# A change to a kernel

A Trainium2 kernel in raw Bass. Each change is traced through the code before it is run; then its result is given, and at the end why.

## The inputs

From the reference program:

~~~python
kernel_name = 'mk_xattn_ffn_d2_seqx_r8_d917f8'
~~~

The reference program's inputs, by name, type and shape:

~~~text
x: float32 [32, 128, 128]
ctx_1024: float32 [32, 77, 128]
mask_SxS2_bk1: bool [128, 77]
mask_BxS2_bf0: bool [32, 77]
L0_xattn_Wq: float32 [128, 128]
L0_xattn_bq: float32 [128]
L0_xattn_Wk: float32 [128, 128]
L0_xattn_bk: float32 [128]
L0_xattn_Wv: float32 [128, 128]
L0_xattn_bv: float32 [128]
L0_xattn_Wo: float32 [128, 128]
L0_xattn_bo: float32 [128]
L0_ffn_Wg: float32 [8, 128]
L0_ffn_W1: float32 [8, 128, 512]
L0_ffn_W2: float32 [8, 512, 128]
L1_xattn_q_w: float32 [128, 128]
L1_xattn_q_b: float32 [128]
L1_xattn_k_w: float32 [128, 128]
L1_xattn_k_b: float32 [128]
L1_xattn_v_w: float32 [128, 128]
L1_xattn_v_b: float32 [128]
L1_xattn_o_w: float32 [128, 128]
L1_xattn_o_b: float32 [128]
L1_ffn_gate_w: float32 [8, 128]
L1_ffn_gate_b: float32 [8]
L1_ffn_w1: float32 [8, 128, 176]
L1_ffn_b1: float32 [8, 176]
L1_ffn_w3: float32 [8, 128, 176]
L1_ffn_b3: float32 [8, 176]
L1_ffn_w2: float32 [8, 176, 128]
L1_ffn_b2: float32 [8, 128]
L1_ffn_sw1: float32 [128, 176]
L1_ffn_sb1: float32 [176]
L1_ffn_sw3: float32 [128, 176]
L1_ffn_sb3: float32 [176]
L1_ffn_sw2: float32 [176, 128]
L1_ffn_sb2: float32 [128]
~~~

## The kernel

This version passes the check below. Parts that the changes do not touch are left out, as marked.

~~~python
from contextlib import ExitStack
import numpy as np
import concourse.bass as bass
from concourse import mybir
F32 = mybir.dt.float32
BF16 = mybir.dt.bfloat16
U8 = mybir.dt.uint8
U32 = mybir.dt.uint32
ALU = mybir.AluOpType
ACT = mybir.ActivationFunctionType
AX = mybir.AxisListType
B, T, D = 32, 128, 128
TK = 77
H, DH = 16, 8
G, J = 4, 4
# ... lines 16 to 19 left out
GK = J * TK
# ... lines 21 to 36 left out
def shape_constants():
# ... lines 38 to 41 left out
    q, k = np.arange(T)[:, None], np.arange(TK)[None, :]
    c[:, C_BAND:C_BAND + TK] = np.where((k < q - WINDOW) | (k > q), MASKED, 0.0)
# ... lines 44 to 53 left out
    return c
GROUPS_AT = (
    ((0, 4, 0), (4, 4, 4), (8, 4, 8), (12, 4, 12), (16, 4, 0), (20, 2, 4), (22, 2, 6), (24, 2, 8), (26, 2, 10), (28, 4, 12)),
# ... lines 57 to 78 stand in the diff
    return [g for g, (b0, size, _) in enumerate(groups) if b0 <= n < b0 + size][0]
def ring_slot(groups, n):
    b0, _, at = groups[group_of(groups, n)]
    return at + n - b0
def tenant_before(groups, g):
    _, size, at = groups[g]
    for h in range(g - 1, -1, -1):
        if groups[h][2] < at + size and at < groups[h][2] + groups[h][1]:
            return h
    return None
def in_lane(groups, g):
    return sum(size for i, (_, size, _) in enumerate(groups) if i % LANES == g % LANES and i <= g)
# ... lines 91 to 94 left out
def normed_rows(k):
    if k >= B:
        return {B: [B - 4, B - 3], B + 1: [B - 2, B - 1]}.get(k, [])
# ... lines 98 to 108 stand in the diff
    def __init__(self, sem):
        self.sem, self.n = sem, 0
# ... lines 111 to 118 left out
def attention(nc, st, layer, w):
    rope = layer == 1
    groups = GROUPS_AT[layer]
    START = -6 if rope else -4
    ctx, sh = st["ctx"], st["shared"]
    def sb(name, shape, dt=F32):
        return ctx.enter_context(nc.sbuf_tensor(f"{name}_{layer}", shape, dt))
    def sem(name):
        return ctx.enter_context(nc.semaphore(f"{name}_{layer}"))
# ... lines 128 to 130 left out
    W = sb("W", [128, len(names), 128])
    cols = sb("cols", [128, len(names)])
    wt = {n: W[:, i, :] for i, n in enumerate(names)}
    bias = {n: cols[:, i:i + 1] for i, n in enumerate(names)}
    bv = sb("bv", [128, 128])
    bo = st["parts"][:, NBE + layer * D:NBE + (layer + 1) * D]
    kT, vs, pr, pT, ctxT = sh["kT"], sh["vs"], sh["pr"], sh["pT"], sh["ctxT"]
# ... lines 138 to 146 left out
    if rope:
        yc = swap[:, 0:1024].rearrange("p (j k s d) -> p j k s d", j=2, k=2, s=2)
        qcos, qsin = (swap[:, at:at + 2 * T].rearrange("p (s t) -> p s t", s=2) for at in (1024, 1280))
        lg = swap[:, 1536:1664].rearrange("p (g b e) -> p g b e", g=2, b=8)
        shift, prob = (swap[:, at:at + 64].rearrange("p (b e) -> p b e", b=8) for at in (1664, 1728))
        best, total, rtotal = (swap[:, at:at + 8] for at in (1792, 1800, 1808))
        gb = sb("gb", [128, E])
        bandb = sb("bandb", [128, TK], BF16)
    else:
# ... lines 156 to 158 left out
        bias_qk = sb("bias_qk", [128, 2, TK], BF16)
        am8 = sb("am8", [128, TK], U8)
        negA = sb("negA", [128, TK])
        amT8 = sb("amT8", [TK, 128], U8)
        keepA = sb("keepA", [TK, 128])
        padT8 = sb("padT8", [TK, B], U8)
        keepP = sb("keepP", [TK, B])
# ... lines 166 to 168 left out
    S, ptp, M0, M1 = sh["S"], sh["ptp"], sh["M0"], sh["M1"]
    OT, O = M0[:, 0:2 * T], M0[:, 2 * T:4 * T]
    Y, Qp, Qrp, lgp, rankp = M1[:, 0:T], M1[:, T:2 * T], M1[:, 2 * T:3 * T], M1[:, 384:384 + 2 * E], M1[:, 400:400 + 9 * E]
    consts_in = sem("consts_in")
    ctx_in = None if rope else [sem(f"ctx_in{i}") for i in range(2)]
    masks_set = sem("masks_set")
# ... lines 175 to 183 left out
    rows_ready = sem("rows_ready")
# ... lines 185 to 187 left out
    products_taken = sem("products_taken")
# ... lines 189 to 205 left out
    scattered = st["scattered"][layer]
# ... lines 207 to 210 left out
        x_taken = sem("x_taken")
        q_set = sem("q_set")
# ... lines 213 to 219 stand in the diff
    def wait(eng, s, value):
        if value > 0:
# ... lines 222 to 224 left out
    def fill_up(eng, experts):
        eng.wait_ge(st["maps_ready"], layer + 1)
        for e in experts:
            count = 128 * (1 if e < E - 1 else 1 + PAST)
            first = nc.s_assert_within(eng.value_load(st["fill"][0:1, e:e + 1]), 0, (e + 1) * REGION - 128,
                                       skip_runtime_bounds_check_because="a region has room for all the tokens")
            eng.dma_start(rows[bass.ds(first, count), :], st["filling"][e * 128:e * 128 + count, :]).then_inc(filled, 16)
    def k_chunk(c):
        return slice(c * KB * TK, min(B, (c + 1) * KB) * TK)
    def k_banks(c):
        n = (min(B, (c + 1) * KB) - c * KB) * TK
# ... lines 236 to 238 left out
    def sync(sp):
# ... lines 240 to 244 left out
        def store_shared(n):
            sp.wait_ge(rows_ready, n + 1)
            sp.dma_start(rows[SHARED + n * 128:SHARED + (n + 1) * 128, 0:D], out_rows[:, ring_slot(groups, n), 0, 0:D])\
                .then_inc(shared_out[group_of(groups, n) % LANES], 16)
        if rope:
# ... lines 250 to 264 stand in the diff
            sp.wait_ge(st["consts_in"], st["n_consts"])
            sp.dma_start(st["parts_dram"].rearrange("k (p n) -> p k n", p=NBP), st["bias_parts"][:, :, :])\
                .then_inc(st["bias_out"], 16)
            sp.wait_ge(st["bias_out"], 16)
            sp.dma_start(st["parts"][0:3, :], st["parts_dram"]).then_inc(st["bias_in"], 16)
# ... lines 270 to 276 stand in the diff
                    store_shared(n)
                yield k
    def rows_stored(eng, g):
        eng.wait_ge(shared_out[g % LANES], 16 * in_lane(groups, g))
    def rows_in_place(sp):
        if rope:
            fill_up(sp, range(E))
        else:
            fill_up(sp, range(E - 1, E // 2 - 1, -1))
        for g in range(len(groups) - LANES, len(groups)):
# ... lines 287 to 292 stand in the diff
        sp.dma_start(bv[:, :], w["bv"].partition_broadcast(128)).then_inc(consts_in, 16)
        sp.dma_start(gb[:, :], w["gb"].partition_broadcast(128)).then_inc(consts_in, 16)
    def gpsimd(pool):
        steps = Steps(pool_step)
        zero = st["zero"]
        if not rope:
            nc.gpsimd.memset(mv[:, :, :, :], 1.0).then_inc(mv_set, 1)
# ... lines 300 to 304 left out
            nc.gpsimd.memset(out_rows[:, :, :, :], 0.0).then_inc(mv_set, 1)
            nc.gpsimd.memset(onesb[:, :], 1.0).then_inc(mv_set, 1)
            pool.wait_ge(mv_set, 3)
        pool.wait_ge(consts_in, n_const)
        pool.wait_ge(st["consts_in"], st["n_consts"])
        if rope:
            nc.gpsimd.tensor_copy(bandb[:, :], cst[:, C_BAND:C_BAND + TK]).then_inc(masks_set, 1)
        def norms(k):
            t = (k + 4) // 2
            pool.wait_ge(mv_ready, t + 1)
            wait(pool, rstd_ready, t)
            means = mv[:, t % 2, :, 0]
            steps.mark(nc.gpsimd.tensor_tensor(negm[:, :], zero[:, 0:4].bitcast(F32), means, ALU.subtract))
            steps.then(pool, nc.gpsimd.tensor_tensor(vare[:, :], mv[:, t % 2, :, 1], cst[:, C_EPS:C_EPS + 4], ALU.add))
            steps.then(pool, nc.gpsimd.tensor_tensor(rstd[:, t % 2, :], vare[:, :], cst[:, C_HALF:C_HALF + 4], ALU.pow))
            nc.gpsimd.tensor_tensor(nmr[:, t % 2, :], negm[:, :], rstd[:, t % 2, :], ALU.mult).then_inc(rstd_ready, 1)
        def keys(n):
            pool.wait_ge(k_turned, n // KB + 1)
            wait(pool, s_ready, n - 1)
            if not rope:
                pool.wait_ge(masks_set, 1)
                steps.mark(nc.gpsimd.tensor_tensor(
                    bias_qk[:, n % 2, :], negA[:, :], negP[:, n * TK:(n + 1) * TK], ALU.add))
            nc.gpsimd.tensor_tensor(
                kexp[:, n % 2, :, :], kT[:, n * TK:(n + 1) * TK].unsqueeze(1).broadcast_to([128, J, TK]),
                cst[:, C_HM:C_HM + J].unsqueeze(2).broadcast_to([128, J, TK]), ALU.mult).then_inc(kexp_ready, 1)
        def padded_values(n):
# ... lines 332 to 334 left out
            for i in range(2):
                last = nc.gpsimd.tensor_tensor(
                    own[:, :, 2 * 16 * i:2 * 16 * i + DH],
                    vs[:, n, i * 64:(i + 1) * 64].rearrange("k (b d) -> k b d", d=DH),
                    bv[0:TK, i * 64:(i + 1) * 64].rearrange("k (b d) -> k b d", d=DH), ALU.add)
# ... lines 340 to 346 left out
        def turn_queries(n):
            pool.wait_ge(products_taken, n + 1)
            nc.gpsimd.tensor_tensor(qT[:, n % 2, :], qcos[:, n % 2, :], qsin[:, n % 2, :], ALU.add).then_inc(q_set, 1)
        def index(g):
            b0, size, at = groups[g]
            pool.wait_ge(rows_ready, b0 + size)
            h = tenant_before(groups, g)
            if h is not None:
                pool.wait_ge(scattered[h % LANES], 32 * in_lane(groups, h))
            nc.gpsimd.tensor_tensor(out_rows[:, at:at + size, :, D:D + 1].bitcast(U32), st["dest"][:, b0:b0 + size, :].unsqueeze(3),
                                    zero[:, 0:1].unsqueeze(1).unsqueeze(1).broadcast_to([128, size, 2, 1]), ALU.add)\
                .then_inc(idx_set, 1)
        def scatter(n):
            g = group_of(groups, n)
            if n == groups[g][0]:
                index(g)
                pool.wait_ge(pos_ready, g + 1)
                pool.wait_ge(idx_set, g + 1)
            for k in range(2):
# ... lines 366 to 378 stand in the diff
                turn_queries(k + 1)
            if live(k + 2):
                keys(k + 2)
            for n in sends.get(k, ()):
                scatter(n)
            yield k
    def k_copy(act, c):
        act.wait_ge(k_ready, c + 1)
# ... lines 387 to 389 left out
    def v_copy(act, c):
        act.wait_ge(v_ready, c + 1)
        nc.scalar.activation(vs[:, c * VB:(c + 1) * VB, :], ptp[c % 2][0:TK, :, :], ACT.Copy).then_inc(v_copied, 1)
    def early_copies(act, what, c0, c1, first_fill):
        if (what, c0) == ("k", 0):
            act.wait_ge(consts_in, n_const)
        if what == "fill":
# ... lines 397 to 402 left out
    def scalar(act):
        def normalised(n):
# ... lines 405 to 408 left out
            at = n % 2
            nc.scalar.activation(xn[:, n % 2, :], row(n), ACT.Identity, bias=nmr[:, j % 2, at:at + 1],
                                 scale=rstd[:, j % 2, at:at + 1]).then_inc(xn_ready, 1)
        def router_rows(n):
            p = n // 2
            act.wait_ge(rstd_ready, p + 5)
            g = group_of(groups, n)
            h = tenant_before(groups, g)
            if h is not None:
                act.wait_ge(scattered[h % LANES], 32 * in_lane(groups, h))
                if rope:
                    act.wait_ge(shared_out[h % LANES], 16 * in_lane(groups, h))
            at = 2 + n % 2
            nc.scalar.activation(out_rows[:, ring_slot(groups, n), :, 0:D], row(n).unsqueeze(1).broadcast_to([128, 2, D]), ACT.Identity,
                                 bias=nmr[:, p % 2, at:at + 1], scale=rstd[:, p % 2, at:at + 1]).then_inc(rows_ready, 1)
        def turned_copy(k):
            act.wait_ge(turned_ready, k + 3)
            more = turned_rows(k)
            first = 0 if live(k - 2) else T if live(k + 2) else 2 * T
            end = (2 + len(more)) * T if more else 2 * T if live(k + 2) else T
            nc.scalar.activation(turned[:, first:end], M1[:, first:end], ACT.Copy).then_inc(turned_copied, 1)
        def exps(n, r):
            act.wait_ge(pt_ready, n * G + (r + 1))
            nc.scalar.activation(pT[:, r, :, :], ptp[r % 2][0:TK, :, :], ACT.Exp, scale=SCALE).then_inc(exp_done, 1)
# ... lines 433 to 435 left out
        def second_exp(g):
            size = groups[g][1]
            act.wait_ge(shift_ready, g + 1)
            nc.scalar.activation(gap[:, 1, 0:size], gap[:, 0, 0:size], ACT.Exp).then_inc(prob_ready, 1)
        def router_exp(g):
# ... lines 441 to 458 stand in the diff
            if not rope and -4 <= k < 0:
                v_copy(act, 2 * k + 8)
# ... lines 461 to 465 left out
            for n in normed_rows(k):
                router_rows(n)
# ... lines 468 to 473 stand in the diff
        n = min(B, (c + 1) * KB) - c * KB
        tab = [cst[:, at:at + TK].unsqueeze(1).broadcast_to([128, n, TK]) for at in (C_COS, C_SIN)]
        kc, kr = (t[:, k_chunk(c)] for t in (kT, ks))
        if part == 0:
            dve.wait_ge(k_copied, c + 1)
            turns.mark(nc.vector.tensor_tensor(kc.rearrange("p (b k) -> p b k", k=TK), kc.rearrange("p (b k) -> p b k", k=TK),
                                               tab[0], ALU.mult))
        elif part == 1:
            turns.mark(nc.vector.tensor_tensor(kr.rearrange("p (b k) -> p b k", k=TK), kr.rearrange("p (b k) -> p b k", k=TK),
# ... lines 483 to 486 left out
    def vector(dve):
        steps = Steps(dve_step)
        V = nc.vector
        dve.wait_ge(st["consts_in"], st["n_consts"])
        def do(ins):
            steps.then(dve, ins)
        def norm_stats(k):
# ... lines 494 to 500 left out
            if live(2 * p):
                dve.wait_ge(products_taken, k + 2)
            for at, n in of:
                last = V.bn_stats(stats[:, at, :], row(n))
            do(last)
            for at, n in of:
                last = V.bn_aggr(mv[:, t % 2, at, :], stats[:, at, :])
# ... lines 508 to 512 left out
        def take_logits(n, at):
            g = group_of(groups, n)
            logits = lgp[:, at * E:(at + 1) * E]
            if rope:
                return V.tensor_copy(lg[:, g % 2, n - groups[g][0], :], logits)
            do(V.max(topv[:, n, :], logits))
            return V.max_index(topi[:, n, :], topv[:, n, :], logits)
        def shift_logits(g):
            size = groups[g][1]
            logits = lg[:, g % 2, 0:size, :]
            do(V.tensor_reduce(best[:, 0:size], logits, AX.X, ALU.max))
            V.tensor_tensor(shift[:, 0:size, :], logits, over_e(best[:, 0:size], size), ALU.subtract).then_inc(shift_ready, 1)
        def softmax_logits(g):
            size = groups[g][1]
            pg, kg = prob[:, 0:size, :], key[:, g % 2, 0:size, :]
            dve.wait_ge(prob_ready, g + 1)
            do(V.tensor_reduce(total[:, 0:size], pg, AX.X, ALU.add))
            do(V.reciprocal(rtotal[:, 0:size], total[:, 0:size]))
            do(V.tensor_tensor(pg, pg, over_e(rtotal[:, 0:size], size), ALU.mult))
            do(V.tensor_tensor(kg, pg, over_b(gb[:, :], size), ALU.add))
        def choose(g):
            b0, size, at = groups[g]
            if rope:
                for b in range(size):
                    last = V.max(topv[:, b0 + b, :], key[:, g % 2, b, :])
                do(last)
                for b in range(size):
                    last = V.max_index(topi[:, b0 + b, :], topv[:, b0 + b, :], key[:, g % 2, b, :])
                do(last)
            do(V.tensor_copy(picked[:, :, 0:size], topi[:, b0:b0 + size, 0:2].rearrange("p b k -> p k b")))
            chosen = oh[:, :, 0:size, :]
            do(V.tensor_tensor(chosen, cst[:, C_SLOT:C_SLOT + E].unsqueeze(1).unsqueeze(1).broadcast_to([128, 2, size, E]),
                               picked[:, :, 0:size].unsqueeze(3).broadcast_to([128, 2, size, E]), ALU.is_equal))
            V.tensor_tensor(both[:, 0:size, :], oh[:, 0, 0:size, :], oh[:, 1, 0:size, :], ALU.add).then_inc(both_ready, 1)
            if not rope:
                V.tensor_tensor(gap[:, 0, 0:size], topv[:, b0:b0 + size, 1], topv[:, b0:b0 + size, 0], ALU.subtract).then_inc(shift_ready, 1)
            if rope:
                do(V.tensor_tensor(posk[:, :, 0:size, :], chosen, prob[:, 0:size, :].unsqueeze(1).broadcast_to([128, 2, size, E]), ALU.mult))
                do(V.tensor_reduce(out_rows[:, at:at + size, :, D + 1].rearrange("p b k -> p k b"), posk[:, :, 0:size, :],
                                   AX.X, ALU.add))
        def place_reads(g):
            size = groups[g][1]
# ... lines 555 to 557 left out
        def place(g, taken):
            b0, size, at = groups[g]
            if not rope:
                first, second = (out_rows[:, at:at + size, c, D + 1] for c in range(2))
                dve.wait_ge(prob_ready, g + 1)
                do(V.tensor_scalar(gap[:, 0, 0:size], gap[:, 1, 0:size], 1.0, None, ALU.add))
                do(V.reciprocal(first, gap[:, 0, 0:size]))
                V.tensor_tensor(second, gap[:, 1, 0:size], first, ALU.mult)
            dve.wait_ge(products_taken, taken)
            do(V.tensor_tensor(posk[:, :, 0:size, :], oh[:, :, 0:size, :],
                               pos[:, 0:size, :].unsqueeze(1).broadcast_to([128, 2, size, E]), ALU.mult))
            do(V.tensor_reduce(posf[:, :, 0:size], posk[:, :, 0:size, :], AX.X, ALU.add))
# ... lines 570 to 589 stand in the diff
            V.scalar_tensor_tensor(qcos[:, n % 2, :], Qp, bias["q"], cst[:, C_COS:C_COS + T], ALU.add, ALU.mult)
            return V.scalar_tensor_tensor(qsin[:, n % 2, :], Qrp, bias["qr"], cst[:, C_SIN:C_SIN + T], ALU.add, ALU.mult)
        def take_products(k):
            dve.wait_ge(products_ready, k + 3)
            if live(k - 2):
                last = V.tensor_tensor(row(k - 2), row(k - 2), Y, ALU.add)
            if live(k + 2):
                last = queries(k + 2)
            for at, n in enumerate(turned_rows(k)):
                last = take_logits(n, at)
# ... lines 600 to 606 stand in the diff
            sc = S[:, :, 0:GK].rearrange("p g (j k) -> p g j k", k=TK)
            do(V.tensor_reduce(mx[:, :].rearrange("p (g j) -> p g j", g=G), sc, AX.X, ALU.max))
            V.tensor_tensor(
                pr[:, n % 2, :, :].rearrange("p (g j) k -> p g j k", g=G), sc,
                mx[:, :].rearrange("p (g j) -> p g j", g=G).unsqueeze(3).broadcast_to([128, G, J, TK]),
                ALU.subtract).then_inc(sub_done, 1)
        def normalise(n):
            heads = O.rearrange("p (h c) -> p h c", h=H)
            dve.wait_ge(o_ready, n + 1)
            do(V.reciprocal(rden[:, :], heads[:, :, DH]))
            V.scalar_tensor_tensor(
                an[:, :].rearrange("p (h d) -> p h d", d=DH), heads[:, :, 0:DH],
                1.0 if rope else nz[:, n:n + 1], rden[:, :].unsqueeze(2).broadcast_to([128, H, DH]),
                ALU.mult, ALU.mult).then_inc(norm_done, 1)
        steps.mark(V.tensor_copy(carry[:, 0, :], cst[:, C_FIRST:C_FIRST + E]))
        if not rope:
            steps.mark(V.tensor_copy(beforeb[:, :], cst[:, C_BEFORE:C_BEFORE + 128]))
            dve.wait_ge(mv_set, 3)
        else:
            dve.wait_ge(consts_in, n_const)
        def before_scores(k):
            if k == -4 and not rope:
                bias1, part, rest = st["bias"], st["bias_parts"], st["bias_rest"]
                do(V.tensor_copy(part[:, 0, :], bias1[:, :]))
                do(V.tensor_tensor(rest[:, 0, :], bias1[:, :], part[:, 0, :], ALU.subtract))
# ... lines 632 to 637 stand in the diff
                V.tensor_scalar(keepA[:, :], amT8[:, :], -1.0, 1.0, ALU.mult, ALU.add)
                V.tensor_scalar(keepP[:, :], padT8[:, :], -1.0, 1.0, ALU.mult, ALU.add).then_inc(masks_set, 1)
            if k == -1 and not rope:
                dve.wait_ge(counts_ready, 1)
# ... lines 642 to 665 stand in the diff
        end = carry[:, len(groups) % 2, :]
        do(V.tensor_copy(fill[:, :], end))
        do(V.tensor_tensor(tmap[:, 0, :], end, first, ALU.subtract))
        do(V.tensor_scalar(cu[:, 0, :], tmap[:, 0, :], 127.0, None, ALU.add))
        do(V.tensor_scalar(cu[:, 1, :], cu[:, 0, :], 7, None, ALU.logical_shift_right))
# ... lines 671 to 677 stand in the diff
        def by_expert(a):
            return a.unsqueeze(1).broadcast_to([128, SLOTS, E - 1])
        slot = cst[:, C_SLOT:C_SLOT + SLOTS]
# ... lines 681 to 694 stand in the diff
        moving = ctxT[:, k_chunk(c)]
        banks = k_banks(c)
        last = nc.tensor.matmul(banks[0], wt["k"], moving, start=True, stop=True)
        if rope:
            last = nc.tensor.matmul(banks[1], wt["kr"], moving, start=True, stop=True)
        last.then_inc(k_ready, 1)
    def project_values(pe, c):
        if not rope and c < 2:
            pe.wait_ge(k_copied, KCH)
        wait(pe, v_copied, c - 1)
        for t in range(VB):
            n = c * VB + t
            last = nc.tensor.matmul(ptp[c % 2][0:TK, t, :], ctxT[:, n * TK:(n + 1) * TK], wt["v"], start=True, stop=True)
        last.then_inc(v_ready, 1)
    def early_products(pe, what, c0, c1):
        if (what, c0) == ("k", 0):
            pe.wait_ge(consts_in, n_const)
        for c in range(c0, c1):
            if what == "k":
                project_keys(pe, c)
            else:
                project_values(pe, c)
    def keys_copied(eng):
        eng.wait_ge(k_copied, KCH)
    def tensor(pe):
        def scores(n):
            if rope:
                pe.wait_ge(q_set, n + 1)
            else:
                pe.wait_ge(products_taken, n + 1)
# ... lines 725 to 730 left out
            for g in range(G):
                last = nc.tensor.matmul(S[:, g, 0:GK], identb[:, :], masks.unsqueeze(1).broadcast_to([128, J, TK]),
                                        start=False, stop=True)
            last.then_inc(s_ready, 1)
        def transpose_group(n, r):
            if r == 0:
                pe.wait_ge(sub_done, n + 1)
                if n == 0:
                    pe.wait_ge(v_copied, VCH)
            wait(pe, exp_done, n * G + (r - 1))
            for j in range(J):
                last = nc.tensor.transpose(ptp[r % 2][0:TK, j, :], pr[:, n % 2, r * J + j, :], ident)
            last.then_inc(pt_ready, 1)
        def value_group(n, r):
# ... lines 745 to 749 left out
            for j in range(J):
                at = (s * J + j) * VW + 16 * i
                last = nc.tensor.matmul(OT[32 * j:32 * j + 32, s * T:(s + 1) * T], vm[:, n % 2, at:at + 32], pT[:, r, j, :],
# ... lines 753 to 755 left out
        def turn_output(n):
            pe.wait_ge(ot_copied, n + 1)
            for s in range(2):
                last = nc.tensor.transpose(O[:, s * T:(s + 1) * T], OTs[:, s, :], ident)
            last.then_inc(o_ready, 1)
        def turn_rows(k):
            wait(pe, products_taken, k + 2)
            if live(k - 2):
                pe.wait_ge(norm_done, k - 1)
                last = nc.tensor.transpose(M1[:, 0:T], an[:, :], ident)
            if live(k + 2):
                pe.wait_ge(xn_ready, k + 3)
                last = nc.tensor.transpose(M1[:, T:2 * T], xn[:, k % 2, :], ident)
            for at, n in enumerate(turned_rows(k)):
                pe.wait_ge(rows_ready, n + 1)
                last = nc.tensor.transpose(M1[:, (2 + at) * T:(3 + at) * T], out_rows[:, ring_slot(groups, n), 0, 0:D], ident)
            last.then_inc(turned_ready, 1)
        def ranks(g):
            size = groups[g][1]
# ... lines 775 to 782 left out
        def products(k):
            wait(pe, turned_copied, min(k, B + 2) + 3)
            if k == B + 3:
                pe.wait_ge(products_taken, k + 2)
            if live(k - 2):
                nc.tensor.matmul(Y, aT, wt["o"], start=True, stop=False)
                last = nc.tensor.matmul(Y, st["three"][:, :], bo, start=False, stop=True)
            if live(k + 2):
                last = nc.tensor.matmul(Qp, wt["q"], xT, start=True, stop=True)
                if rope:
                    last = nc.tensor.matmul(Qrp, wt["qr"], xT, start=True, stop=True)
            for at, _ in enumerate(turned_rows(k)):
                last = nc.tensor.matmul(lgp[:, at * E:(at + 1) * E], xrT[at], st["Wg"][layer][:, :], start=True, stop=True)
# ... lines 796 to 816 stand in the diff
                turn_output(k - 2)
                if not rope and k == 2:
                    pe.wait_ge(st["bias_in"], 16)
            if live(k):
                scores(k)
# ... lines 822 to 828 stand in the diff
                transpose_group(a, 3)
                value_group(a, 0)
# ... lines 831 to 846 stand in the diff
    HU = U // 2
    F = F1 if two else F0
# ... lines 849 to 855 left out
    def sem(name):
        return ctx.enter_context(nc.semaphore(f"{name}_e{layer}"))
# ... lines 858 to 866 left out
    S = sh["S"]
# ... lines 868 to 877 left out
    ys_out = st["ys_out"][layer]
# ... lines 879 to 901 left out
    def expert(eng, n):
        i = routed(n)
        if i is None:
# ... lines 905 to 911 left out
    def load(sp, n):
        s, i = n % U, routed(n)
        wait(sp, xsT_ready, n - (U - 1))
        if routed(n - U) is not None:
            wait(sp, xi_copied, noted_before(n - U + 1))
            wait(sp, ys_ready, n - U + 1)
        if i is not None:
            r = nc.s_assert_within(sp.value_load(rowmap[0:1, i:i + 1]), 0, SHARED - 128,
                                   skip_runtime_bounds_check_because="the map's rows are those of its experts' tiles")
# ... lines 921 to 985 left out
    def vector(dve):
# ... lines 987 to 1007 left out
        def add_results(c):
            dve.wait_ge(results_in[c], 32)
            for half in range(2):
                b0 = c * U + half * HU
                dve.wait_ge(ys_ready, slot_of(b0 + HU - 1) + 1)
                xb = x[:, b0:b0 + HU, :]
                steps.then(dve, V.tensor_tensor(xb, xb, yg[:, 0, b0:b0 + HU, :], ALU.add))
                V.tensor_tensor(xb, xb, yg[:, 1, b0:b0 + HU, :], ALU.add).then_inc(x_done, 1)
# ... lines 1016 to 1031 left out
    def tensor(pe):
        pe.wait_ge(st["weights_in"], st["n_weights"])
        pe.wait_ge(st["bias_in"], 16)
        def take(n):
# ... lines 1036 to 1069 left out
        for n in range(NS + late):
            if live(n):
                widen(n, of[n])
            if live(n + 2):
                take(n + 2)
                if two and n + 2 == FIRST:
                    maps_set(pe)
# ... lines 1077 to 1081 left out
            yield n
    return {"load": load, "results_stored": results_stored, "combine": combine if two else None, "gpsimd": gpsimd, "scalar": scalar,
            "vector": vector, "tensor": tensor}
def build(nc, dram):
    with ExitStack() as ctx:
# ... lines 1087 to 1091 left out
        st = {"ctx": ctx, "x": sb("x_res", [128, B, D]), "cst": sb("cst", [128, C_END]), "identb": sb("identb", [128, 128], BF16),
              "Wg": [sb(f"Wg{l}", [128, E]) for l in range(2)],
              "dest": sb("dest", [128, B, 2], U32), "fill": sb("fill", [128, E], I32),
              "out_rows": sb("out_rows", [128, RING, 2, RW]), "onesb": sb("onesb", [128, 128], BF16),
              "beforeb": sb("beforeb", [128, 128], BF16), "mv": sb("mv", [128, 2, 4, 2]), "vm": sb("vm", [TK, 2, 8 * VW]),
              "tiles": sb("tiles", [128, 4, E]), "tiles_u": sb("tiles_u", [128, 2, E], U32), "one": sb("one", [128, E]), "zero": sb("zero", [128, E], U32),
# ... lines 1098 to 1100 left out
        st["ctxT_dram"], st["n_consts"], st["n_weights"] = dram["ctxT"], 16 * 5 + 4, 16 * 4
# ... lines 1102 to 1112 left out
        early = sb("early", [128, B * TK])
        pTb = sb("pT", [128, G * J * T])
        sh = {"kT": sb("kT", [128, B * TK]), "vs": sb("vs", [TK, B, D]), "pr": sb("pr", [128, 2, H, TK]), "ctxT": early,
              "pT": pTb[0:TK, :].rearrange("p (g j t) -> p g j t", g=G, j=J),
# ... lines 1117 to 1119 left out
              "turned": sb("turned", [128, 4 * T]), "qT": sb("qT", [128, 2, T]), "kexp": sb("kexp", [128, 2, J, TK]),
# ... lines 1121 to 1131 left out
        sh["hb"], sh["hm"] = (hw[:, at:at + 2 * F1].rearrange("p (s f) -> p s f", s=2) for at in (0, 2 * F1))
# ... lines 1133 to 1136 left out
        sh["M0"], sh["M1"] = pb("M0", [128, 512]), pb("M1", [128, 512])
# ... lines 1138 to 1141 left out
        for name in ("consts_in", "ident_ready", "weights_in", "maps_ready", "x_out", "bias_split", "bias_out", "bias_in", "h_set"):
# ... lines 1143 to 1150 left out
        names = ("W", "cols", "bv")
        a0 = attention(nc, st, 0, {**{k: dram[f"a0_{k}"] for k in names + ("am", "amT", "pad", "padT")},
                                   "rows": rows[0], "prefetch": prefetch})
        e0 = experts(nc, st, 0, {**w0, "rows": rows[0], "results": results[0]}, a0["maps_set"], a0["x_updated"])
        a1 = attention(nc, st, 1, {**{k: dram[f"a1_{k}"] for k in names}, "gb": dram["e1_gb"], "rows": rows[1],
                                   "results": results[0], "prefetch": []})
        e1 = experts(nc, st, 1, {**w1, "rows": rows[1], "results": results[1]}, a1["maps_set"], a1["x_updated"])
# ... lines 1158 to 1160 left out
        def with_slots(part, slots):
            for k in part:
                for _ in range(SLOTS_AT.get(k, 0)):
                    next(slots)
            run(slots)
# ... lines 1166 to 1171 stand in the diff
                sp.dma_start(st["Wg"][l][:, :], dram[f"e{l}_Wg"]).then_inc(st["consts_in"], 16)
            sp.dma_start(st["bias"][:, :], dram["e1_B"]).then_inc(st["consts_in"], 16)
            sp.dma_start(st["dest"][:, :, :], dram["dest"]).then_inc(st["consts_in"], 16)
            run(a0["sync"](sp))
            a1["early_loads"](sp)
            a0["rows_in_place"](sp)
# ... lines 1178 to 1180 left out
            for k in a1["sync"](sp):
                if k in STORED_AT:
                    a1["rows_stored"](sp, STORED_AT.index(k))
# ... lines 1184 to 1188 left out
            a1["rows_in_place"](sp)
            for g in range(len(GROUPS_AT[1]) - LANES, len(GROUPS_AT[1])):
                a1["rows_stored"](sp, g)
# ... lines 1192 to 1195 left out
        def _(pool):
            nc.gpsimd.memset(st["one"][:, :], 1.0).then_inc(st["consts_in"], 1)
            nc.gpsimd.memset(st["three"][:, :], 1.0).then_inc(st["consts_in"], 1)
            nc.gpsimd.memset(parts[:, :], 0.0).then_inc(st["consts_in"], 1)
            nc.gpsimd.memset(st["zero"][:, :], 0).then_inc(st["consts_in"], 1)
# ... lines 1201 to 1203 left out
            run(a0["gpsimd"](pool))
# ... lines 1205 to 1208 left out
        def _(act):
            for k in a0["scalar"](act):
                for what, c0, c1 in COPIES_AT.get(k, ()):
                    a1["early_copies"](act, what, c0, c1, a0["fill_up"])
# ... lines 1213 to 1215 left out
        def _(dve):
            dve.wait_ge(st["consts_in"], st["n_consts"])
            nc.vector.tensor_copy(st["identb"][:, :], st["cst"][:, C_ID:C_ID + 128]).then_inc(st["ident_ready"], 1)
            run(a0["vector"](dve))
            for n in e0["vector"](dve):
                if 0 <= n - 4 < 3 * KCH:
# ... lines 1222 to 1224 left out
        def _(pe):
            for k in a0["tensor"](pe):
                for what, c0, c1 in FRONT_AT.get(k, ()):
# ... lines 1228 to 1231 left out
def layout(v):
# ... lines 1233 to 1240 left out
    out["ctxT"] = a["ctx_1024"].transpose(2, 0, 1).reshape(D, B * TK)
    q = "L0_xattn_"
    out["a0_W"] = np.stack([a[q + n].T for n in ("Wq", "Wk", "Wv")] + [a[q + "Wo"].T[lanes]], 1)
    out["a0_cols"] = np.stack([a[q + n] for n in ("bq", "bk", "bv", "bo")], 1)
    out["a0_bv"] = a[q + "bv"]
# ... lines 1246 to 1254 left out
    f = {k: np.concatenate([a["L1_ffn_" + k], a["L1_ffn_s" + k][None]]) for k in ("w1", "w3", "b1", "b3", "w2", "b2")}
# ... lines 1256 to 1261 left out
    out["e1_B"] = np.concatenate([np.concatenate([f["b1"], f["b3"]], 1).reshape(-1), a["L0_xattn_bo"], a["L1_xattn_o_b"], rest])
# ... lines 1263 to 1265 left out
def kernel(**inputs):
# ... lines 1267 to 1270 left out
    dram = {k: nc.dram_tensor(f"in_{k}", t.shape, mybir.dt.from_np(t.dtype), kind="ExternalInput").ap()
            for k, t in arrays.items()}
    dram["out"] = nc.dram_tensor("out_x", (B, T, D), F32, kind="ExternalOutput").ap()
# ... lines 1274 to 1276 left out
~~~

## The check

Each version is built for the chip and then run in the instruction-level simulator with its race detector on. The run must end, and the outputs must be finite and agree with the reference within bounds. A version can fail by a data race, a semaphore race, a deadlock, NaN or inf, wrong values, a read of memory that it has not written, or a refusal by the build. The simulator fills memory that was never written with NaN and refuses most reads of bytes that still belong to an earlier tile.

## Change 1, to the kernel above

~~~diff
--- before.py
+++ after.py
@@ -57,22 +57,23 @@
     ((0, 4, 0), (4, 4, 4), (8, 4, 8), (12, 4, 12), (16, 4, 0), (20, 2, 4), (22, 2, 6), (24, 4, 8), (28, 4, 12)))
 RING = 16
 LANES = 4
-SOFTMAX_AT = ((), (9, 13, 17, 21, 25, 27, 29, 32, 34))
-KEYS_AT = ((), (10, 14, 18, 22, 26, 28, 30, 32, 34))
-CHOOSE_AT = ((9, 13, 17, 21, 25, 27, 29, 31, 32, 34), (11, 15, 19, 23, 27, 29, 31, 32, 34))
-RANK_AT = ((10, 14, 18, 22, 26, 28, 30, 32, 33, 35), (12, 16, 20, 24, 28, 30, 32, 33, 35))
+SOFTMAX_AT = ((), (9, 13, 17, 21, 25, 27, 29))
+KEYS_AT = ((), (10, 14, 18, 22, 26, 28, 30))
+CHOOSE_AT = ((9, 13, 17, 21, 25, 27, 29, 31), (11, 15, 19, 23, 27, 29, 31))
+RANK_AT = ((10, 14, 18, 22, 26, 28, 30, 32, 34, 35), (12, 16, 20, 24, 28, 30, 32, 34, 35))
 KB = 6
 KCH = -(-B // KB)
 VB = 4
 VCH = B // VB
 VW = 48
-LAST = 40
+STORED_AT = (19, 23, 25, 27, 31)
 SHARED_FIRST = 18
-STORED_AT = (19, 23, 25, 27, 31)
 FIRST_LOADS_AT = 25
-FRONT_AT = {33: (("k", 0, 2),), 35: (("k", 2, KCH), ("v", 0, VCH))}
-COPIES_AT = {34: (("k", 0, 2),), 35: (("k", 2, KCH), ("fill", 0, 0), ("v", 0, VCH))}
-SLOTS_AT = {33: 3, 34: 4, 35: 2, 40: 1, 41: 1, 42: 1}
+TAIL = ("divide", "turn last but one", "products last but one", "normalise last", "choose last but one", "turn last", "products last",
+        "shift last", "softmax last", "choose last", "rank last", "fills", "tiles", "maps")
+FRONT_AT = {"products last but one": (("k", 0, 1),), "products last": (("k", 1, 2),), "rank last": (("k", 2, KCH), ("v", 0, VCH))}
+COPIES_AT = {"turn last": (("k", 0, 1),), "shift last": (("k", 1, 2),), "rank last": (("k", 2, KCH), ("fill", 0, 0), ("v", 0, VCH))}
+SLOTS_AT = {step: 1 for step in TAIL}
 def live(n):
     return 0 <= n < B
 def group_of(groups, n):
@@ -98,11 +99,11 @@
     return [k - 4] if live(k - 4) else []
 def sent_in(layer):
     plan, queue = {}, []
-    for k in range(LAST):
+    for k in range(B + 4):
         for g, (b0, size, _) in enumerate(GROUPS_AT[layer]):
-            if RANK_AT[layer][g] == (k if k > B else k - 1) or k == B + 1 and RANK_AT[layer][g] == B:
+            if RANK_AT[layer][g] == k - 1 and k <= B + 1 or RANK_AT[layer][g] == k and k > B + 1:
                 queue += range(b0, b0 + size)
-        take = 1 if k < B - 3 else 2 if k <= B else len(queue)
+        take = 1 if k < B - 3 or k == B + 1 else 2 if k <= B else len(queue)
         plan[k], queue = queue[:take], queue[take:]
     return plan
 class Steps:
@@ -213,7 +214,7 @@
     else:
         mv_set, counts_ready = sem("mv_set"), sem("counts_ready")
     maps_done = sem("maps_done")
-    n_const = 16 * (4 if rope else 3 + 4)
+    n_const = 16 * (4 if rope else 5)
     rows = w["rows"]
     RANK = RANK_AT[layer]
     ENDS = [b0 + size for b0, size, _ in groups]
@@ -250,15 +251,12 @@
             load_results(0)
             load_results(1)
         else:
-            sp.dma_start(W[:, :, :], w["W"]).then_inc(consts_in, 16)
-            sp.dma_start(cols[:, :], w["cols"]).then_inc(consts_in, 16)
-            for at, (b0, b1) in enumerate(((0, 2 * KB), (2 * KB, B))):
-                sp.dma_start(ctxT[:, b0 * TK:b1 * TK], st["ctxT_dram"][:, b0 * TK:b1 * TK]).then_inc(ctx_in[at], 16)
-            sp.dma_start(bv[:, :], w["bv"].partition_broadcast(128)).then_inc(consts_in, 16)
+            sp.dma_start(ctxT[:, 2 * KB * TK:], st["ctxT_dram"][:, 2 * KB * TK:]).then_inc(ctx_in[1], 16)
             sp.dma_start(am8[:, :], w["am"]).then_inc(consts_in, 16)
             sp.dma_start(amT8[:, :], w["amT"]).then_inc(consts_in, 16)
             sp.dma_start(pad8[:, :], w["pad"].partition_broadcast(128)).then_inc(consts_in, 16)
             sp.dma_start(padT8[:, :], w["padT"]).then_inc(consts_in, 16)
+            sp.dma_start(bv[:, :], w["bv"].partition_broadcast(128)).then_inc(consts_in, 16)
             for at, (b0, b1) in enumerate(((2, 8), (8, B))):
                 sp.dma_start(x[:, b0:b1, :], st["x_dram"][:, b0:b1, :]).then_inc(st["x_in"][1 + at], 16)
             sp.wait_ge(st["bias_split"], 1)
@@ -270,7 +268,7 @@
         for dst, src in w["prefetch"]:
             sp.dma_start(dst, src).then_inc(st["weights_in"], 16)
         if rope:
-            for k in range(START, LAST):
+            for k in range(START, B + 2):
                 if k % 2 and live(k + 9):
                     load_results((k + 9) // 2)
                 for n in normed_rows(k):
@@ -287,6 +285,10 @@
             sp.wait_ge(scattered[g % LANES], 32 * in_lane(groups, g))
         sp.wait_ge(filled, 16 * E)
         maps_set(sp)
+    def first_loads(sp):
+        sp.dma_start(W[:, :, :], w["W"]).then_inc(ctx_in[0], 16)
+        sp.dma_start(cols[:, :], w["cols"]).then_inc(ctx_in[0], 16)
+        sp.dma_start(ctxT[:, 0:2 * KB * TK], st["ctxT_dram"][:, 0:2 * KB * TK]).then_inc(ctx_in[0], 16)
     def early_loads(sp):
         sp.dma_start(W[:, :, :], w["W"]).then_inc(consts_in, 16)
         sp.dma_start(cols[:, :], w["cols"]).then_inc(consts_in, 16)
@@ -366,13 +368,11 @@
                 nc.gpsimd.indirect_dma_start(rows[:, :], bass.IndirectOffsetOnAxis(posi[:, k, n:n + 1], 0),
                                              out_rows[:, ring_slot(groups, n), k, :], None).then_inc(scattered[g % LANES], 16)
         sends = sent_in(layer)
-        for k in range(START, LAST):
+        for k in range(START, B + 4):
             if rope and k % 2 and live(k + 5):
                 take_results((k + 5) // 2)
-            if k % 2 == 0 and -4 <= k <= B:
+            if k % 2 == 0 and -4 <= k <= B + 2:
                 norms(k)
-            if k == B + 1:
-                norms(B + 2)
             if live(k):
                 padded_values(k)
             if rope and live(k + 1):
@@ -441,18 +441,19 @@
             size = groups[g][1]
             act.wait_ge(shift_ready, g + 1)
             nc.scalar.activation(prob[:, 0:size, :], shift[:, 0:size, :], ACT.Exp).then_inc(prob_ready, 1)
-        act.wait_ge(consts_in, n_const)
         if not rope:
             for c in range(KCH):
                 k_copy(act, c)
-        for k in range(START, LAST):
+            act.wait_ge(ctx_in[0], 48)
+        act.wait_ge(consts_in, n_const)
+        for k in range(START, B + 1):
             a = k - 1
             if live(a):
                 exps(a, 0)
                 exps(a, 1)
                 exps(a, 2)
                 exps(a, 3)
-            if -2 <= k <= B + 2:
+            if -2 <= k:
                 turned_copy(k)
             if not rope and k - 1 in CHOOSE_AT[0]:
                 second_exp(CHOOSE_AT[0].index(k - 1))
@@ -468,6 +469,26 @@
             if rope and k in SOFTMAX_AT[1]:
                 router_exp(SOFTMAX_AT[1].index(k))
             yield k
+        last = len(groups) - 1
+        for step in TAIL:
+            if step == "divide":
+                if rope:
+                    router_exp(last - 1)
+            if step == "turn last but one":
+                turned_copy(B + 1)
+            if step == "normalise last":
+                if not rope:
+                    second_exp(last - 1)
+                for n in normed_rows(B + 1):
+                    router_rows(n)
+            if step == "turn last":
+                turned_copy(B + 2)
+            if step == "shift last":
+                if rope:
+                    router_exp(last)
+                else:
+                    second_exp(last)
+            yield step
     turns = Steps(turn_step) if rope else None
     def turn_keys(dve, i):
         c, part = i // 3, i % 3
@@ -570,20 +591,13 @@
             V.tensor_copy(posi[:, :, b0:b0 + size], posf[:, :, 0:size]).then_inc(pos_ready, 1)
         def router(k):
             if k in SOFTMAX_AT[layer] + KEYS_AT[layer] + CHOOSE_AT[layer]:
-                dve.wait_ge(products_taken, k + (2 if k < B else 3))
-            if rope and k in SOFTMAX_AT[1]:
-                new = SOFTMAX_AT[1].index(k)
-                if CHOOSE_AT[1][new - 1] == k:
-                    choose(new - 1)
-                shift_logits(new)
-                if KEYS_AT[1][new] == k:
-                    softmax_logits(new)
-                    choose(new)
-                return
+                dve.wait_ge(products_taken, k + 2)
+            if k in CHOOSE_AT[layer]:
+                choose(CHOOSE_AT[layer].index(k))
             if rope and k in KEYS_AT[1]:
                 softmax_logits(KEYS_AT[1].index(k))
-            if k in CHOOSE_AT[layer]:
-                choose(CHOOSE_AT[layer].index(k))
+            if rope and k in SOFTMAX_AT[1]:
+                shift_logits(SOFTMAX_AT[1].index(k))
         def queries(n):
             if not rope:
                 return V.tensor_scalar(qT[:, n % 2, :], Qp, bias["q"], None, ALU.add)
@@ -600,7 +614,7 @@
             if k in RANK:
                 last = place_reads(RANK.index(k))
             last.then_inc(products_taken, 1)
-            if k in RANK:
+            if k in RANK and k > B:
                 place(RANK.index(k), k + 3)
         def softmax_shift(n):
             dve.wait_ge(s_ready, n + 1)
@@ -632,6 +646,7 @@
                 do(V.tensor_copy(part[:, 1, :], rest[:, 0, :]))
                 do(V.tensor_tensor(rest[:, 1, :], rest[:, 0, :], part[:, 1, :], ALU.subtract))
                 V.tensor_copy(part[:, 2, :], rest[:, 1, :]).then_inc(st["bias_split"], 1)
+                dve.wait_ge(ctx_in[0], 48)
                 dve.wait_ge(consts_in, n_const)
                 V.tensor_scalar(negA[:, :], am8[:, :], MASKED, None, ALU.mult)
                 V.tensor_scalar(negP[:, :], pad8[:, :], MASKED, None, ALU.mult).then_inc(masks_set, 1)
@@ -642,24 +657,55 @@
                 do(V.tensor_scalar(some[:, :], M0[:, 0:B], 1.0, None, ALU.min))
                 do(V.reciprocal(isome[:, :], some[:, :]))
                 do(V.tensor_tensor(nz[:, :], some[:, :], isome[:, :], ALU.mult))
-        for k in range(START, LAST):
+        for k in range(START, B + 1):
             if live(k - 2):
                 normalise(k - 2)
-            if k % 2 == 0 and -4 <= k <= B:
+            if k % 2 == 0 and -4 <= k:
                 norm_stats(k)
             if k < 0:
                 before_scores(k)
             if live(k):
                 softmax_shift(k)
+                if k - 1 in RANK:
+                    place(RANK.index(k - 1), k + 2)
             if k < B:
                 router(k)
-            if -2 <= k <= B + 3:
+            if -2 <= k:
                 take_products(k)
-            if k >= B:
-                router(k)
-            if k == B + 1:
+            yield k
+        last = len(groups) - 1
+        for step in TAIL[:TAIL.index("fills")]:
+            if step == "divide":
+                normalise(B - 1)
+                if rope:
+                    dve.wait_ge(products_taken, B + 3)
+                    shift_logits(last - 1)
+                if B in RANK:
+                    place(RANK.index(B), B + 3)
+            if step == "products last but one":
+                take_products(B + 1)
                 norm_stats(B + 2)
-            yield k
+                if rope:
+                    softmax_logits(last - 1)
+            if step == "normalise last" and not rope:
+                choose(last - 1)
+            if step == "choose last but one" and rope:
+                choose(last - 1)
+            if step == "products last":
+                take_products(B + 2)
+            if step == "shift last":
+                dve.wait_ge(products_taken, B + 5)
+                if rope:
+                    shift_logits(last)
+                else:
+                    choose(last)
+            if step == "softmax last" and rope:
+                softmax_logits(last)
+            if step == "choose last" and rope:
+                choose(last)
+            if step == "rank last":
+                take_products(B + 3)
+            yield step
         steps.wait(dve)
         fill, tmap, cu, big = st["fill"], st["tiles"], st["tiles_u"], sh["big"]
         first = cst[:, C_FIRST:C_FIRST + E]
@@ -671,7 +717,7 @@
         do(V.tensor_copy(tmap[:, 1, :], cu[:, 1, :]))
         do(V.tensor_tensor_scan(tmap[:, 2, :], st["one"][:, :], tmap[:, 1, :], 0.0, ALU.mult, ALU.add))
         dve.sem_inc(st["maps_ready"], 1)
-        yield LAST
+        yield "fills"
         do(V.tensor_scalar(tmap[:, 3, :], tmap[:, 1, :], -128.0, float(REGION), ALU.mult, ALU.add))
         def by_slot(a):
             return a.unsqueeze(2).broadcast_to([128, SLOTS, E - 1])
@@ -681,14 +727,14 @@
         slot_e, slot_row = st["slot_f"][:, 0, :], st["slot_f"][:, 1, :]
         do(V.tensor_tensor(big[:, 0, :, 0:E - 1], by_slot(slot), by_expert(tmap[:, 2, 0:E - 1]), ALU.is_ge))
         do(V.tensor_reduce(slot_e, big[:, 0, :, 0:E - 1], AX.X, ALU.add))
-        yield LAST + 1
+        yield "tiles"
         steps.mark(V.tensor_copy(st["emap"][:, 0:SLOTS], slot_e))
         do(V.tensor_tensor(big[:, 1, :, 0:E - 1], big[:, 0, :, 0:E - 1], by_expert(tmap[:, 3, 0:E - 1]), ALU.mult))
         do(V.tensor_reduce(slot_row, big[:, 1, :, 0:E - 1], AX.X, ALU.add))
         do(V.scalar_tensor_tensor(slot_row, slot, 128.0, slot_row, ALU.mult, ALU.add))
         V.tensor_copy(st["rowmap"][:, 0:SLOTS], slot_row).then_inc(maps_done, 1)
         dve.wait_ge(maps_done, 1)
-        yield LAST + 2
+        yield "maps"
     def project_keys(pe, c):
         if rope:
             wait(pe, k_copied, c - 1)
@@ -796,21 +842,24 @@
             if k in RANK:
                 last = ranks(RANK.index(k))
             last.then_inc(products_ready, 1)
+        if not rope:
+            pe.wait_ge(ctx_in[0], 48)
+            for c in range(KCH):
+                if c == 2:
+                    pe.wait_ge(ctx_in[1], 16)
+                project_keys(pe, c)
         pe.wait_ge(consts_in, n_const)
         pe.wait_ge(st["consts_in"], st["n_consts"])
         pe.wait_ge(st["ident_ready"], 1)
-        if not rope:
-            for c in range(KCH):
-                pe.wait_ge(ctx_in[0 if c < 2 else 1], 16)
-                project_keys(pe, c)
-            pe.wait_ge(mv_set, 3)
-            pe.wait_ge(masks_set, 2)
-            nc.tensor.matmul(M0[:, 0:B], keepA[:, :], keepP[:, :], start=True, stop=True).then_inc(counts_ready, 1)
-        else:
+        if rope:
             pe.wait_ge(masks_set, 1)
-        for k in range(START, LAST):
+        for k in range(START, B + 1):
             a = k - 1
             if not rope and -4 <= k < 0:
+                if k == -1:
+                    pe.wait_ge(mv_set, 3)
+                    pe.wait_ge(masks_set, 2)
+                    nc.tensor.matmul(M0[:, 0:B], keepA[:, :], keepP[:, :], start=True, stop=True).then_inc(counts_ready, 1)
                 project_values(pe, 2 * k + 8)
                 project_values(pe, 2 * k + 9)
             if live(k - 2):
@@ -822,7 +871,7 @@
             if live(a):
                 transpose_group(a, 0)
                 transpose_group(a, 1)
-            if -2 <= k <= B + 2:
+            if -2 <= k:
                 turn_rows(k)
             if live(a):
                 transpose_group(a, 2)
@@ -831,16 +880,30 @@
                 value_group(a, 1)
                 value_group(a, 2)
                 value_group(a, 3)
-            if -2 <= k <= B + 3:
+            if -2 <= k:
                 products(k)
             yield k
+        for step in TAIL:
+            if step == "divide":
+                turn_output(B - 1)
+            if step == "turn last but one":
+                turn_rows(B + 1)
+            if step == "products last but one":
+                products(B + 1)
+            if step == "turn last":
+                turn_rows(B + 2)
+            if step == "products last":
+                products(B + 2)
+            if step == "rank last":
+                products(B + 3)
+            yield step
     def maps_set(eng):
         eng.wait_ge(maps_done, 1)
     def x_updated(dve, n):
         dve.wait_ge(products_taken, n + 5)
     return {"sync": sync, "gpsimd": gpsimd, "scalar": scalar, "vector": vector, "tensor": tensor, "early_loads": early_loads,
             "early_copies": early_copies, "turn_keys": turn_keys, "early_products": early_products, "keys_copied": keys_copied,
-            "rows_stored": rows_stored, "rows_in_place": rows_in_place, "x_updated": x_updated, "maps_set": maps_set, "fill_up": fill_up}
+            "rows_stored": rows_stored, "rows_in_place": rows_in_place, "x_updated": x_updated, "maps_set": maps_set, "first_loads": first_loads, "fill_up": fill_up}
 def experts(nc, st, layer, w, maps_set, x_updated):
     two = layer == 1
     U = 8
@@ -1166,6 +1229,7 @@
         block = ctx.enter_context(nc.Block())
         @block.sync
         def _(sp):
+            a0["first_loads"](sp)
             sp.dma_start(st["cst"][:, :], dram["cst"]).then_inc(st["consts_in"], 16)
             sp.dma_start(st["x"][:, 0:2, :], st["x_dram"][:, 0:2, :]).then_inc(st["x_in"][0], 16)
             for l in range(2):
~~~

### Trace

**Step 1. The diff, hunk by hunk.**
- Tables: later entries of SOFTMAX_AT, KEYS_AT and CHOOSE_AT go; RANK_AT[0] ends 32, 34, 35; `TAIL` names 14 steps, which key FRONT_AT, COPIES_AT and SLOTS_AT.
- `sent_in`: new rule, and `k == B + 1` takes one row.
- `n_const` for layer 0 becomes 80; W, cols and the first ctxT part go to `ctx_in[0]`; new `first_loads`.
- sync ends at B+1; gpsimd ends at B+3, and `norms(B + 2)` moves from k = 33 to k = 34.
- scalar, vector and tensor loops end at k = 32, then the TAIL steps run; `place` is deferred for k ≤ B; router order changes; the count matmul into M0 moves to k = -1.

**Step 2. Do the layer 0 loads balance?** `consts_in` now gets am8, amT8, pad8, padT8 and bv: 5 × 16 = 80 = n_const. `ctx_in[0]` gets W, cols and ctxT: 48, and every wait on it is for 48, the full total. PE waits 48 before `project_keys`, and `ctx_in[1]` 16 before c = 2. ScalarE copies keys behind `k_ready`, which follows PE's wait, so cols has landed. VectorE waits 48 at k = -4, ahead of `queries`. Pool reads bv only behind 80. Closed.

**Step 3. The count matmul.** At k = -1 PE waits `masks_set` 2; VectorE supplies both increments in `before_scores(-4)`. VectorE waits `counts_ready` in its own k = -1, and nothing PE needs before that point comes later on VectorE. M0 is next written by `value_group(0)`, behind `sub_done` 1, which VectorE issues after reading M0. No cycle and no overlap.

**Step 4. Does every row get sent?** Layer 0: rank 28 adds 20, 21 at k = 29; rank 30 adds 22, 23 at k = 31, both sent there; k = 32 sends nothing; k = 33 adds 24, 25 (rank 32) and sends 24; k = 34 adds 26, 27 and sends 25, 26, 27; k = 35 sends 28 to 31. Layer 1: 22 at k = 33; 23 to 27 at k = 34; 28 to 31 at k = 35. No rank equals 33, so no gap in the rule is met. All 32 rows leave.

**Step 5. Does deferred `place` lose data?** For rank k ≤ 31, `place` runs at k+1 before `router(k + 1)`, so `choose` cannot overwrite `oh`, `posk` or `gap` first. Rank 30 goes at 31, ahead of choose at 31. Rank 32 goes in "divide", ahead of `choose(last - 1)`. Ranks 34 and 35 go inside `take_products`. In each case `dve.wait_ge(products_taken, taken)` covers `pos`: for rank 32, taken = 35, which is `take_products(32)`. Clean.

**Step 6. Does the tail lock up?** PE "divide" needs `ot_copied` 32; the copy is in omitted lines, but `turn_output(k - 2)` precedes `turn_rows(k)` on PE and ScalarE copies turned rows at k, so the copy belongs to an earlier trip. `turn_rows(33)` needs `products_taken` 35, `norm_done` 32 and `rows_ready` 30: VectorE's k = 32, its "divide", and ScalarE's k = 32. `turn_rows(34)` needs `rows_ready` 32, so `rstd_ready` 20, so Pool's `norms(34)` at k = 34, so `mv_ready` 20 from "products last but one". Pool's k = 33 scatter needs only `place` from "divide". `products(34)` needs `turned_copied` 37 from "turn last", which precedes `k_copy` there. `second_exp(8)` waits `shift_ready` 9 from "normalise last", before `products(34)` is taken. `products(35)` waits `products_taken` 37. The chain ends.

**Step 7. Layer 1 tail softmax.** `shift_logits(7)` in "divide" covers rows 24 to 27; groups end one product before their `shift_logits`, so these are taken by k = 32. `prob` is rewritten only after `shift_ready` 8, after `choose(6)` at 31. `lg` and `key` alternate by g % 2. Closed.

**Step 8. What did moving `norms(B + 2)` order?** At k = 33 Pool formerly ran `norms(34)` ahead of its scatters. That waits `mv_ready` 20, set after `take_products(33)`, which needs `turn_rows(33)`, which waits `rows_ready` 30, which is ScalarE's `router_rows(28)` and `(29)`. So Pool's k = 33 scatters came after those two rows. Now Pool at k = 33 goes straight to `scatter(24)`.

Does it matter? In layer 0, row 24 is in group 7, lane 7 % 4 = 3. Row 28 is in group 9 at slot 12; `tenant_before` gives group 3, at slots 12 to 15, also lane 3. ScalarE executes `act.wait_ge(scattered[h % LANES], 32 * in_lane(groups, h))`: `scattered[3] >= 128`, meant for group 3's eight DMAs of 16. `scatter(24)` adds 2 × 16 to that same semaphore.

**Step 9. Does something else order them?** Group 7's scatter waits:
- `index(7)`: `rows_ready` 26, and `scattered[2]` for tenant 2. Neither concerns lane 3 or row 28.
- `pos_ready` 8: `place(7)` in "divide". It needs `products_taken` 35, and through `products(32)` ScalarE's `turned_copy(32)`; `prob_ready` 8, `second_exp(7)`; and `normalise(31)`, the OT copy of row 31. The first two precede `for n in normed_rows(k): router_rows(n)` in ScalarE's k = 32. The OT copy sits in omitted lines that also precede it.
- `norms(32)` at Pool's k = 32 only feeds `rstd_ready` 19 to ScalarE.

No earlier wait on `scattered[3]` exists: group 9 is the only one with tenant 3. Group 3's DMAs were issued at Pool k = 23 to 26 on the same queue, but the Trainium skill's DMA page says that a queue gives no completion order, and that DMAs in flight sharing a semaphore can fill each other's count. So 32 from row 24 can stand in for part of group 3's 128, and ScalarE could overwrite slot 12 early.

**Step 10. Is the pattern found elsewhere?** Group 6 on lane 2 against tenant 2: ScalarE first waits at k = 28 (row 24), while group 6 is issued at Pool k = 31 after `products(30)`, hence after ScalarE's k = 30. Ordered. Layer 1's group 7 goes at k = 34, behind `norms(34)`. Ordered. The fault is layer 0's `scatter(24)` alone.

**Step 11. Weighing.** Loads, sends, buffers and the step order hold. The one open place is `scattered[3]`: a wait for 128 that group 7's increments can help meet, since removing `norms` from k = 33 removed the only edge. In timing, group 3 is probably long finished, so values would stay right; an order-based semaphore check should object. The remaining doubt is whether the detector orders DMAs of one queue. The forecast is a semaphore race.

Verdict before the run: it fails with a semaphore race (chance of passing: 27 in 100).

### Result

The version failed with a semaphore race.

~~~text
SemaphoreRace: Pool (I-2441) increments semaphore 115:scattered0_3 from 128 to 144 and is not ordered after Activation (I-4986)'s wait for it >= 128, which can be met by Pool (I-2247) (incremented it to 16), Pool (I-2250) (incremented it to 32), Pool (I-2270) (incremented it to 48), Pool (I-2273) (incremented it to 64), Pool (I-2285) (incremented it to 80), Pool (I-2288) (incremented it to 96), Pool (I-2308) (incremented it to 112), Pool (I-2311) (incremented it to 128) and also by Pool (I-2250) (incremented it to 32), Pool (I-2270) (incremented it to 48), Pool (I-2273) (incremented it to 64), Pool (I-2285) (incremented it to 80), Pool (I-2288) (incremented it to 96), Pool (I-2308) (incremented it to 112), Pool (I-2311) (incremented it to 128) and this update: on hardware the wait may pass after either.
~~~

## Trying a fix

Steps 8 and 9 found it: `scattered0_3` is layer 0's `scattered[3]`, the update from 128 to 144 is `scatter(24)`'s first, and Activation's wait is `router_rows(28)`'s. Pool's k = 33 must again follow `rows_ready` 30, without moving `norms(B + 2)` back.

~~~diff
--- before.py
+++ after.py
@@ -380,4 +380,6 @@
             if live(k + 2):
                 keys(k + 2)
+            if k == B + 1:
+                pool.wait_ge(rows_ready, B - 2)
             for n in sends.get(k, ()):
                 scatter(n)
~~~

`rows_ready` 30 comes after ScalarE's wait for 128, so every update by group 7 follows that wait and the updates it counted; `index(9)`'s later wait is covered too. Rows 28 and 29 need `rstd_ready` 19, given at Pool's k = 32, so no cycle appears. Layer 1 gets the same harmless wait. The main risk is a second fault in the new tail, or in layer 1, that the first one hid. Chance of passing: 80 in 100.

The patched version passed the check.

The passing run confirms that the added wait clears the race with no second fault; the patched version was not run on a chip. It cures the fault: `scatter(24)` now follows the wait for 128. "must again follow `rows_ready` 30" is too strong: 29 already follows row 28's wait. Pool's k = 33 sends now wait for rows 28 and 29, in layer 1 too, where row 22 did not need it.

## Why change 1 failed

A wait for a count is safe from an increment that it did not count if that increment is ordered after the wait, or after the increments that were counted. `scatter(24)` had neither; before the change, `norms(B + 2)` ahead of it gave both. Rows 30 and 31 repeat the wait later; there the second order kept them safe.

A chip could overwrite slot 12 while it is being sent; this was not run on a chip.

The trace in hindsight. The forecast was right; steps 8 and 9 decided it, with the correct lane, semaphore and count.

Step 6: "needs only `place`" is false; `index` also waits on `rows_ready` and, for a reused slot, on `scattered`, as step 9 lists. Step 10: "hence after ScalarE's k = 30" is not shown; `products(30)` proves only `turned_copy(30)`, which precedes that trip's `router_rows(26)`. Row 24's first wait at k = 28 remains ordered.

Step 8's `rows_ready` 30 and step 7's rows rest on the left-out `turned_rows`; `turned_copied` 36 gives step 8 the same edge in print. Step 9's OT copy is not printed either, but the left-out lines of ScalarE's loop all precede `router_rows`. The result settles step 11's doubt: the detector does not take the completion increments of DMAs issued from one queue as ordered.

To carry over. When a wait moves later on an engine, check each semaphore that the work now ahead of it increments. A wait that does not count such an increment is safe from it if the increment is still ordered after that wait or after the increments that the wait counts.
